# A change to a kernel

A Trainium2 kernel in raw Bass. Each change is traced through the code before it is run; then its result is given, and at the end why.

## The inputs

From the reference program:

~~~python
kernel_name = 'mk_xattn_seq_d4_seqx_r8_14e508'
~~~

The reference program's inputs, by name, type and shape:

~~~text
x: float32 [32, 64, 256]
ctx_2048: float32 [32, 64, 256]
mask_BxS2_bf1: bool [32, 64]
mask_BxS2_ik0: int32 [32, 64]
mask_1x1xSxS2_fc1: float32 [1, 1, 64, 64]
mask_Bx1xSxS2_ff1: float32 [32, 1, 64, 64]
L0_xattn_gamma: float32 [64]
L0_xattn_beta: float32 [64]
L0_xattn_Wq: float32 [512, 64]
L0_xattn_bq: float32 [512]
L0_xattn_Wkv: float32 [1024, 64]
L0_xattn_bkv: float32 [1024]
L0_xattn_Wo: float32 [64, 512]
L0_xattn_bo: float32 [64]
L1_xattn_Wq: float32 [256, 256]
L1_xattn_Wk: float32 [256, 256]
L1_xattn_Wv: float32 [256, 256]
L1_xattn_Wo: float32 [256, 256]
L1_xattn_ln_gamma: float32 [256]
L1_xattn_ln_beta: float32 [256]
L1_xattn_gate: float32 [1]
L2_xattn_q_w: float32 [256, 256]
L2_xattn_q_b: float32 [256]
L2_xattn_kv_w: float32 [256, 512]
L2_xattn_kv_b: float32 [512]
L2_xattn_out_w: float32 [256, 256]
L2_xattn_out_b: float32 [256]
L2_xattn_postnorm_w: float32 [256]
L2_xattn_mlp_w1: float32 [256, 1024]
L2_xattn_mlp_b1: float32 [1024]
L2_xattn_mlp_w2: float32 [1024, 256]
L2_xattn_mlp_b2: float32 [256]
L3_xattn_ln1_s: float32 [256]
L3_xattn_ln1_b: float32 [256]
L3_xattn_w_qkv: float32 [256, 768]
L3_xattn_b_qkv: float32 [768]
L3_xattn_w_ao: float32 [256, 256]
L3_xattn_b_ao: float32 [256]
L3_xattn_ln2_s: float32 [256]
L3_xattn_ln2_b: float32 [256]
L3_xattn_w_q: float32 [256, 256]
L3_xattn_b_q: float32 [256]
L3_xattn_w_kv: float32 [256, 512]
L3_xattn_b_kv: float32 [512]
L3_xattn_w_co: float32 [256, 256]
L3_xattn_b_co: float32 [256]
L3_xattn_ln3_s: float32 [256]
L3_xattn_ln3_b: float32 [256]
L3_xattn_w1: float32 [256, 1024]
L3_xattn_b1: float32 [1024]
L3_xattn_w2: float32 [1024, 256]
L3_xattn_b2: float32 [256]
~~~

## The kernel

This version passes the check below. Parts that the changes do not touch are left out, as marked.

~~~python
from contextlib import ExitStack
import numpy as np
import concourse.bass as bass
from concourse import mybir
F32 = mybir.dt.float32
F32R = mybir.dt.float32r
U8 = mybir.dt.uint8
I32 = mybir.dt.int32
ALU = mybir.AluOpType
ACT = mybir.ActivationFunctionType
AX = mybir.AxisListType
P = 128
NSEQ, S, D = 32, 64, 256
PAIRS = NSEQ // 2
KT = D // P
H0 = 8
HEADS, HD = 16, 16
HB = HEADS // KT
HID = 4 * D
MT = HID // P
NEG = -1.0e30
COLS = {}
# ... lines 23 to 28 left out
NCOLS = sum(n for _, n in COLS.values())
ROWS = ["l2_bo", "l2_b2", "l3_bao", "l3_bco", "l3_b2"]
WB = {"q0": (KT, D), "k0": (KT, D), "v0": (KT, D), "o0": (KT, D),
      "q1": (KT, D), "k1": (KT, D), "v1": (KT, D), "o1": (KT, D), "w1": (KT, HID), "w2": (MT, D)}
WC = dict(WB)
WCOLS = sum(a * b for a, b in WB.values())
def attention_fills(a, blocks):
    return ([(a, "s", f, c) for f in range(KT) for c in range(blocks)]
            + [x for f in range(KT) for x in [(a, "t", f, c) for c in range(blocks)] + [(a, "o", f)]]
            + [(a, "p")])
FILLS_B = (["xT", "nT0"] + [(0, "q"), (0, "k", 0), (0, "v", 0)] + attention_fills(0, 1) + ["x2T"]
           + [(1, "q"), (1, "k", 0), (1, "k", 1), (1, "v", 0), (1, "v", 1)] + attention_fills(1, 2)
           + ["nT1", "h0", "h1", "y"])
# ... lines 42 to 47 stand in the diff
    ctx = ExitStack()
    with ctx:
        sb = lambda name, shape, dt=F32: ctx.enter_context(nc.sbuf_tensor(name, shape, dt))
        bank = lambda name: ctx.enter_context(nc.psum_tensor(name, [P, 512], F32))
        sems = []
        def sem(name):
            sems.append(ctx.enter_context(nc.semaphore(name)))
            return sems[-1]
# ... lines 56 to 59 left out
        cols = sb("cols", [P, NCOLS])
        col = lambda name: cols[:, COLS[name][0]:COLS[name][0] + COLS[name][1]]
        gate = sb("gate", [P, 1])
        tanh_gate = sb("tanh_gate", [P, 1])
        bv_raw = sb("bv_raw", [S, H0])
# ... lines 65 to 68 left out
        out_bias0 = sb("out_bias0", [P, 1])
        wb = sb("wb", [P, WCOLS])
        wc = sb("wc", [P, WCOLS])
        def weights(tile, table):
            got, at = {}, 0
# ... lines 74 to 77 left out
        WBt, WCt = weights(wb, WB), weights(wc, WC)
        fold = sb("fold", [P, 20])
        FOLD = {"bk1": (0, KT), "bv1": (2, KT), "q3": (4, KT), "k3": (6, KT), "v3": (8, KT), "q4": (10, KT), "b1": (12, MT)}
        fcol = lambda name: fold[:, FOLD[name][0]:FOLD[name][0] + FOLD[name][1]]
# ... lines 82 to 107 stand in the diff
        rec_a = sb("rec_a", [P, 2, KT])
        x1 = sb("x1", [P, D])
        scores_bank = [bank("scores0"), bank("scores1")]
        transposed_bank = bank("transposed")
# ... lines 112 to 118 stand in the diff
            T = Stage()
            T.banks, T.fills, T.W = banks, {f: n for n, f in enumerate(fills)}, W
            t = lambda n, shape, dt=F32: sb(f"{name}_{n}", shape, dt)
            T.c = t("c", [P, D])
            T.stats, T.mv, T.eps, T.msq, T.rstd = t("stats", [P, 6]), t("mv", [P, 2]), t("eps", [P, 1]), t("msq", [P, 1]), t("rstd", [P, 1])
# ... lines 124 to 143 left out
        B = stage("b", [bank("b_bank0")], FILLS_B, 2, WBt)
        B.x2T = sb("b_x2T", [P, KT, P])
        C = stage("c", [bank("c_bank0"), bank("c_bank1")], FILLS_C, 1, WCt)
        def views(scratch, table):
            got, at = [], 0
# ... lines 149 to 152 left out
        rows, wq_raw, wk_raw, wo_raw = views(B.kblk[:, :, :, :, :, :].rearrange("p f c b h k -> p (f c b h k)"),
                                             ((P, len(ROWS), D), (P, H0, P), (P, H0, P), (S, H0, S)))
        wv_raw, spread = views(B.p[:, :, :].rearrange("p f k -> p (f k)"), ((S, H0, P), (P, 4 * KT, P)))
        spread = spread.rearrange("p (n k) q -> p n k q", k=KT)
# ... lines 157 to 162 left out
        m4_raw = sb("m4_raw", [P, S])
        m4_mul = sb("m4_mul", [P, S])
# ... lines 165 to 171 stand in the diff
            n = T.fills[name]
            i, k = n % len(T.banks), n // len(T.banks)
            if k:
                eng.wait_ge(T.free[i], k)
            return T.banks[i]
        def filled(T, ins, name):
            ins.then_inc(T.full[T.fills[name] % len(T.banks)], 1)
# ... lines 179 to 184 left out
        def bc(ap, axis, n):
            ap = ap.unsqueeze(axis)
            shape = list(ap.shape)
            shape[axis] = n
            return ap.to_broadcast(shape)
        mm = nc.tensor.matmul
        def load_a(sp, i):
# ... lines 192 to 211 stand in the diff
                sp.wait_ge(loaded, n)
                sp.sem_inc(setup["raw"], 1)
            @block.gpsimd
            def _(pool):
                pool.memset(ident[:, :], 0.0).then_inc(setup["zeros"], 1)
                pool.memset(head_mask[:, :], 1.0).then_inc(setup["zeros"], 1)
                pool.memset(mean_of_all[:, :], 1.0 / P).then_inc(setup["consts"], 1)
                pool.memset(minus_half[:, :], -0.5).then_inc(setup["consts"], 1)
                pool.memset(B.v[:, :, :, :, :, :], 0.0).then_inc(setup["consts"], 1)
                pool.memset(C.v[:, :, :, :, :, :], 0.0).then_inc(setup["consts"], 1)
                pool.wait_ge(setup["zeros"], 2)
                pool.affine_select(out=ident[:, :], in_=ident[:, :], compare_op=ALU.not_equal, fill=1.0,
                                   base=0, pattern=[[-1, P]], channel_multiplier=1).then_inc(setup["consts"], 1)
                pool.affine_select(out=head_mask[:, :], in_=head_mask[:, :], compare_op=ALU.is_ge, fill=0.0,
                                   base=0, pattern=[[-HD, HB]], channel_multiplier=1).then_inc(setup["zeros"], 1)
                pool.wait_ge(setup["zeros"], 3)
                pool.affine_select(out=head_mask[:, :], in_=head_mask[:, :], compare_op=ALU.is_ge, fill=0.0,
                                   base=HD - 1, pattern=[[HD, HB]], channel_multiplier=-1).then_inc(setup["consts"], 1)
            @block.tensor
            def _(pe):
                pe.wait_ge(setup["raw"], 1)
                for h in range(H0):
                    last = mm(scores_bank[0][:, h * S:(h + 1) * S], wv_raw[:, h, :], wo_raw[:, h, :], start=True, stop=True)
                last.then_inc(setup["mid_ps"], 1)
                for h in range(H0):
                    for half in range(2):
# ... lines 238 to 265 stand in the diff
                for n, (split, raw) in enumerate(((wq_split, wq_raw), (wk_split, wk_raw))):
                    dve.tensor_copy(split[:, :, :], raw[:, :, :]).then_inc(setup["step"], 1)
                    dve.wait_ge(setup["step"], n + 1)
                    dve.tensor_tensor(split[S:P, :, :], raw[S:P, :, :], split[S:P, :, :].bitcast(F32), ALU.subtract)
                dve.wait_ge(setup["mid_ps"], 2)
                dve.tensor_copy(wvo_hi[:, :], scores_bank[0][:, :]).then_inc(setup["step"], 1)
# ... lines 272 to 307 stand in the diff
                sp.dma_start(m1_raw[b * S:(b + 1) * S, :], dram["mask1"][bass.ds(2 * i + b, 1), :].rearrange("o k -> (o k)").partition_broadcast(S)).then_inc(loaded, 16)
                sp.dma_start(m2_raw[b * S:(b + 1) * S, :], dram["mask2"][bass.ds(2 * i + b, 1), :].rearrange("o k -> (o k)").partition_broadcast(S)).then_inc(loaded, 16)
            return 5 * 16
        def load_c(sp, i):
            sp.dma_start(C.c[:, :], dram["ctx"][pair(i)].rearrange("n c s -> (n c) s")).then_inc(loaded, 16)
            sp.dma_start(m4_raw[:, :], dram["mask4"][pair(i)].rearrange("n q k -> (n q) k")).then_inc(loaded, 16)
            return 2 * 16
        nc.all_engine_barrier(sems_to_clear=clear)
        def head_step(h, k=0.0):
            return 8 + 4.75 * h + k
        def pe_a():
            yield 1
            pe = nc.tensor
            pe.wait_ge(A["mv"], 2)
            mm(project_bank[:, 0:2], mean_of_all[:, :], mv_a[:, :, 0], start=True, stop=True).then_inc(A["mean_ps"], 1)
            yield 3
            pe.wait_ge(A["var"], 1)
            mm(project_bank[:, 2:4], mean_of_all[:, :], small_a[:, 3, :], start=True, stop=True).then_inc(A["var_ps"], 1)
            yield 6
            pe.wait_ge(A["csplit"], 1)
# ... lines 328 to 340 stand in the diff
                mm(project_bank[:, :], wq_split[:, h, :], x_hi[:, :, :], start=True, stop=False)
                mm(project_bank[:, :], wq_split[:, h, :], x_lo[:, :, :], start=False, stop=True).then_inc(A["q_ps"], 1)
            def project_keys(h):
                pe.wait_ge(A["q_lo"], h + 1)
                mm(project_bank[:, :], wk_split[:, h, :], c_hi[:, :, :], start=True, stop=False)
                mm(project_bank[:, :], wk_split[:, h, :], c_lo[:, :, :], start=False, stop=True).then_inc(A["k_ps"], 1)
            def score(h, n):
                pe.wait_ge(A["k_lo"], h + 1)
# ... lines 349 to 358 stand in the diff
                if n:
                    pe.wait_ge(A["pt0"], h + 1)
                elif h:
                    pe.wait_ge(A["pt1"], h)
                for qt in range(KT):
# ... lines 364 to 367 left out
            def attend(h):
                pe.wait_ge(A["pt0"], h + 1)
                pe.wait_ge(A["pt1"], h + 1)
                for kt in range(KT):
                    for n in range(2):
                        last = mm(attended_bank[n * S:(n + 1) * S, 0:D], v_a[:, n, kt, h * S:(h + 1) * S], pt_a[:, n, kt, :],
                                  start=h == 0 and kt == 0, stop=h == H0 - 1 and kt == KT - 1)
                last.then_inc(A["att"], 1)
            yield head_step(0)
            project(0)
            yield head_step(0, 0.5)
# ... lines 379 to 399 stand in the diff
            dve = nc.vector
            yield 0
            for n in range(2):
                dve.bn_stats(stats_a[:, n, :], x_dup[:, n, :]).then_inc(A["stats"], 1)
            dve.wait_ge(A["stats"], 2)
            for n in range(2):
                dve.bn_aggr(mv_a[:, n, :], stats_a[:, n, :]).then_inc(A["mv"], 1)
            yield 2
            mean, dev, sq, var, eps, scale, shift, bias = (small_a[:, j, :] for j in range(8))
            dve.wait_ge(A["mean_ps"], 1)
            dve.tensor_copy(mean, project_bank[:, 0:2]).then_inc(A["mean"], 1)
            dve.wait_ge(A["mean"], 1)
            dve.tensor_tensor(dev, mv_a[:, :, 0], mean, ALU.subtract).then_inc(A["dev"], 1)
            dve.wait_ge(A["dev"], 1)
            dve.tensor_tensor(sq, dev, dev, ALU.mult).then_inc(A["sq"], 1)
            dve.wait_ge(A["sq"], 1)
            dve.tensor_tensor(var, sq, mv_a[:, :, 1], ALU.add).then_inc(A["var"], 1)
            yield 4
            dve.wait_ge(A["chi"], 1)
# ... lines 419 to 424 stand in the diff
            dve.wait_ge(A["rstd"], 1)
            dve.tensor_scalar(scale, bias, col("l0_gamma"), None, ALU.mult).then_inc(A["scale"], 1)
            dve.wait_ge(A["scale"], 1)
            dve.tensor_tensor(shift, mean, scale, ALU.mult).then_inc(A["shift"], 1)
            dve.wait_ge(A["shift"], 1)
            dve.tensor_scalar(bias, shift, -1.0, col("l0_beta"), ALU.mult, ALU.add).then_inc(A["bias"], 1)
            dve.wait_ge(A["bias"], 1)
            for n in range(2):
# ... lines 433 to 449 stand in the diff
                dve.wait_ge(A["max"], 2 * h + n + 1)
                if h:
                    dve.wait_ge(A["exp"], 2 * h - 1 + n)
                dve.tensor_scalar(nmax_a[:, n, :], max_a[:, n, :], -(S ** -0.5), None, ALU.mult).then_inc(A["nmax"], 1)
            yield head_step(0, 0.25)
            low_queries(0)
            yield head_step(0, 0.75)
# ... lines 457 to 482 stand in the diff
            if b_runs:
                dve.wait_ge(B.full[0], 1)
                dve.wait_ge(B.s["res"], 1)
            dve.tensor_tensor(x1[:, :], attended_bank[:, 0:D], res_a[:, :], ALU.add).then_inc(A["x1"], 1)
        def act_a():
            act = nc.scalar
            yield 0
# ... lines 490 to 511 stand in the diff
                if h:
                    act.wait_ge(A["trans"], 2 * h - 1 + n)
                    act.wait_ge(A["rec"], 2 * h - 1 + n)
                for qt in range(KT):
                    last = act.activation(p_a[:, n, qt, :], scores_bank[n][:, qt * D:(qt + 1) * D], ACT.Exp, scale=S ** -0.5,
                                          bias=nmax_a[:, n, qt:qt + 1], accum_out=sum_a[:, n, qt:qt + 1])
                last.then_inc(A["exp"], 1)
            yield head_step(0, 0.25)
# ... lines 520 to 547 stand in the diff
            for h in range(H0):
                for n in range(2):
                    yield head_step(h, 2.25)
                    pool.wait_ge(A["rec"], 2 * h + n + 1)
                    for qt in range(KT):
                        last = pool.tensor_scalar(p_a[:, n, qt, :], p_a[:, n, qt, :], rec_a[:, n, qt:qt + 1], 1.0, ALU.mult, ALU.mult)
                    last.then_inc(A["prob"], 1)
# ... lines 555 to 558 left out
        B.blocks, C.blocks = (1, 2), (1, 1)
# ... lines 560 to 585 left out
        def pe_attention(T, a, base):
            pe, blocks = nc.tensor, T.blocks[a]
# ... lines 588 to 623 left out
        def dve_attention(T, a, base, masked):
            dve, blocks = nc.vector, T.blocks[a]
# ... lines 626 to 631 left out
            for f in range(KT):
                i = 2 * a + f + 1
                for c in range(blocks):
                    yield base + 1.5 + f + 0.5 * c
                    ps = wait_fill(T, dve, (a, "s", f, c))
                    ins = masked(c, ps[:, :].rearrange("p (h k) -> p h k", h=HB), view(f)[:, c, :, :])
# ... lines 638 to 675 left out
        def pool_keys(T, a, c, base, f):
            pool, blocks = nc.gpsimd, T.blocks[a]
# ... lines 678 to 684 left out
        def pool_attention(T, a, base, mask_add):
            pool, blocks = nc.gpsimd, T.blocks[a]
# ... lines 687 to 703 left out
            nc.gpsimd.tensor_tensor(T.res[:, :], src, row_bias[:, row, :], ALU.add).then_inc(T.s["res"], 1)
        def dve_norm(T, n, step, src, eps, rms=False):
# ... lines 706 to 711 left out
            mean, var = T.mv[:, 0:1], T.mv[:, 1:2]
            if rms:
                dve.scalar_tensor_tensor(T.msq[:, :], mean, mean, var, ALU.mult, ALU.add).then_inc(T.s["msq"], 1)
                dve.wait_ge(T.s["msq"], 1)
                var = T.msq[:, :]
            dve.tensor_scalar(T.eps[:, :], var, eps, None, ALU.add).then_inc(T.s["eps"], 1)
# ... lines 718 to 728 left out
            nc.gpsimd.tensor_tensor(T.rstd[:, :], T.eps[:, :], minus_half[:, 0:1], ALU.pow).then_inc(T.s["rstd"], 1)
# ... lines 730 to 746 left out
        def dve_bias(T, step, name, dst, bias):
# ... lines 748 to 750 left out
            ins = nc.vector.tensor_tensor(dst, ps[:, 0:n * P].rearrange("p (m t) -> p m t", t=P), bc(bias, 2, P), ALU.add)
            release(T, ins, name)
        def pe_mlp(T, n, step):
            pe = nc.tensor
            for half in range(2):
                yield step + 1.5 * half
                written(T, pe, f"nT{n}")
                ps = fill_bank(T, pe, f"h{half}")
                for m in range(MT // 2):
                    cols_ = slice((half * MT // 2 + m) * P, (half * MT // 2 + m + 1) * P)
# ... lines 761 to 771 stand in the diff
            for half in range(2):
                m = half * MT // 2
                yield from dve_bias(T, step + 0.7 + 1.5 * half, f"h{half}", T.hid[:, m:m + MT // 2, :], bias[:, m:m + MT // 2])
            yield step + 6
            ps = wait_fill(T, nc.vector, "y")
            nc.vector.wait_ge(T.s["res"], 3)
# ... lines 778 to 785 left out
        def pe_b():
# ... lines 787 to 815 left out
        def dve_b(c_runs):
# ... lines 817 to 841 left out
        def act_b():
            yield from act_copy(B, 1, "xT", B.xT[:, :, :], 2 * D)
            yield from act_norm(B, 0, 0)
            yield from act_copy(B, 3.8, (0, "q"), B.qT[:, :, :], D)
            yield from act_values(B, 0, 0, 4.8)
            yield from act_attention(B, 0, 5)
            yield from act_copy(B, 16.5, "x2T", B.x2T[:, :, :], D)
            for c in range(2):
                yield from act_values(B, 1, c, 18.8 + 0.5 * c)
            yield from act_attention(B, 1, 19)
            yield from act_norm(B, 1, 30)
            yield from act_mlp(B, 34)
        def pool_b():
            yield from pool_residual(B, 0, 0, x1[:, :], 0, lambda pool: None)
            yield from pool_norm(B, 0, 0)
            yield from pool_attention(B, 0, 5, None)
            yield from pool_residual(B, 1, 16.5, B.mid[:, 0, :], 1, lambda pool: written(B, pool, (0, "p")))
            yield from pool_attention(B, 1, 19, None)
            yield from pool_norm(B, 1, 30)
            yield from pool_residual(B, 2, 31.5, B.mid[:, 0, :], 2, lambda pool: written(B, pool, (1, "p")))
        def pe_c():
            pe = nc.tensor
            yield 0
            pe_transposes(C, "xT", [C.c])
            yield from pe_norm(C, 0, 0)
            yield 3.5
            written(C, pe, "nT0")
            pe_project_T(C, (0, "q"), C.W["q0"], C.xnT)
            yield 4
            pe_project_T(C, (0, "k", 0), C.W["k0"], C.xnT)
            yield 4.5
            pe_values(C, (0, "v", 0), C.W["v0"], C.xnT)
            yield from pe_attention(C, 0, 5)
            yield from pe_norm(C, 1, 16)
            yield 19.5
            written(C, pe, "nT1")
            pe_project_T(C, (1, "q"), C.W["q1"], C.xnT)
            yield 20
            written(C, pe, "xT")
            pe_project_T(C, (1, "k", 0), C.W["k1"], C.xT)
            yield 20.5
            pe_values(C, (1, "v", 0), C.W["v1"], C.xT)
            yield from pe_attention(C, 1, 21)
            yield from pe_norm(C, 2, 32)
            yield from pe_mlp(C, 2, 36)
        def dve_c():
# ... lines 888 to 906 left out
        def act_c():
            yield from act_copy(C, 1, "xT", C.xT[:, 0:KT, :], D)
            yield from act_norm(C, 0, 0)
            yield from act_values(C, 0, 0, 4.8)
            yield from act_attention(C, 0, 5)
            yield from act_norm(C, 1, 16)
            yield from act_values(C, 1, 0, 20.8)
            yield from act_attention(C, 1, 21)
            yield from act_norm(C, 2, 32)
            yield from act_mlp(C, 36)
        def pool_c():
            yield from pool_residual(C, 0, 0, x3[:, :], 3, lambda pool: None)
            yield from pool_norm(C, 0, 0)
            yield from pool_attention(C, 0, 5, self_add)
            yield from pool_residual(C, 1, 16.5, C.mid[:, 0, :], 4, lambda pool: written(C, pool, (0, "p")))
            yield from pool_norm(C, 1, 16)
            yield 20
            nc.gpsimd.wait_ge(C.s["mask"], 2)
# ... lines 925 to 947 stand in the diff
                        sp.sem_inc(stored, 16)
                    if b and a:
                        sp.wait_ge(B.full[0], 1)
                        sp.wait_ge(B.s["xn"], 1)
                        sp.wait_ge(B.s["mask"], 2)
                    if a:
                        n += load_b(sp, i)
                    if c and b:
                        sp.wait_ge(C.full[0], 1)
                        sp.wait_ge(C.s["mask"], 2)
                    if b:
                        n += load_c(sp, i - 1)
# ... lines 960 to 966 stand in the diff
                    if c:
# ... lines 968 to 983 stand in the diff
        body(2, True, True, True, store=False)
        with nc.Fori(3, PAIRS - 1) as i:
# ... lines 986 to 989 left out
        with nc.Block() as block:
            @block.sync
            def _(sp):
                sp.dma_start(out[pair(PAIRS - 1)].rearrange("n c s -> (n c) s"), y_out[:, :]).then_inc(stored, 16)
                sp.wait_ge(stored, 16)
# ... lines 995 to 999 left out
def kernel(**inputs):
# ... lines 1001 to 1004 left out
    col = lambda v: np.ascontiguousarray(v.reshape(-1, P).T)
# ... lines 1006 to 1037 left out
    dram = {n[3:]: nc.dram_tensor(n, a.shape, mybir.dt.from_np(a.dtype), kind="ExternalInput").ap() for n, a in arrays.items()}
# ... lines 1039 to 1042 left out
~~~

## The check

Each version is built for the chip and then run in the instruction-level simulator with its race detector on. The run must end, and the outputs must be finite and agree with the reference within bounds. A version can fail by a data race, a semaphore race, a deadlock, NaN or inf, wrong values, a read of memory that it has not written, or a refusal by the build. The simulator fills memory that was never written with NaN and refuses most reads of bytes that still belong to an earlier tile.

## Change 1, to the kernel above

~~~diff
--- before.py
+++ after.py
@@ -42,6 +42,26 @@
 FILLS_C = (["xT", "nT0"] + [(0, "q"), (0, "k", 0), (0, "v", 0)] + attention_fills(0, 1)
            + ["nT1"] + [(1, "q"), (1, "k", 0), (1, "v", 0)] + attention_fills(1, 1)
            + ["nT2", "h0", "h1", "y"])
+ORDER = {}
+LENGTH = {"a": 47.0, "b": 41.0, "c": 43.0, "s": 47.0}
+def weave(engine, programs):
+    if engine in ORDER and "s" not in programs:
+        for program in programs.values():
+            next(program)
+        for stage in ORDER[engine]:
+            if stage in programs:
+                next(programs[stage], None)
+        return
+    waiting = []
+    for name, program in programs.items():
+        waiting.append([next(program) / LENGTH[name], name, program])
+    while waiting:
+        first = min(waiting, key=lambda w: (w[0], w[1]))
+        step = next(first[2], None)
+        if step is None:
+            waiting.remove(first)
+        else:
+            first[0] = max(first[0], step / LENGTH[first[1]])
 class Stage:
     pass
 def build(nc, dram, out):
@@ -82,26 +102,24 @@
         row_bias = sb("row_bias", [P, 6, D])
         self_mul = sb("self_mul", [P, S])
         self_add = sb("self_add", [P, S])
-        self_raw = sb("self_raw", [P, S])
         x_dup = sb("x_dup", [P, 2, D])
         c_dup = sb("c_dup", [P, 2, D])
-        x_nat = sb("x_nat", [P, D])
         res_a = sb("res_a", [P, D])
         stats_a = sb("stats_a", [P, 2, 6])
         mv_a = sb("mv_a", [P, 2, 2])
         small_a = sb("small_a", [P, 8, 2])
-        xn_a = sb("xn_a", [P, 2, D])
         x_hi = sb("x_hi", [P, 2, D], F32R)
         x_lo = sb("x_lo", [P, 2, D], F32R)
         c_hi = sb("c_hi", [P, 2, D], F32R)
         c_lo = sb("c_lo", [P, 2, D], F32R)
-        c_split = sb("c_split", [P, 2, D], F32R)
-        q_split = sb("q_split", [P, 2, D], F32R)
-        k_hi = sb("k_hi", [P, 2, D], F32R)
-        k_lo = sb("k_lo", [P, 2, D], F32R)
+        q_split = sb("q_split", [P, 2, 2, D], F32R)
+        k_hi = sb("k_hi", [P, 2, 2, D], F32R)
+        k_lo = sb("k_lo", [P, 2, 2, D], F32R)
+        c_split = k_hi[:, 1, :, :]
         v_a = sb("v_a", [P, 2, KT, H0 * S])
         p_a = sb("p_a", [P, 2, KT, D])
         pt_a = sb("pt_a", [P, 2, KT, D])
+        xn_a = pt_a[:, 0, :, :]
         max_a = sb("max_a", [P, 2, KT])
         nmax_a = sb("nmax_a", [P, 2, KT])
         sum_a = sb("sum_a", [P, 2, KT])
@@ -112,7 +130,7 @@
         project_bank = bank("project")
         attended_bank = bank("attended")
         A = {n: sem("a_" + n) for n in (
-            "stats", "mv", "mean_ps", "mean", "dev", "sq", "var", "var_ps", "eps", "rstd", "scale", "shift", "bias",
+            "x_in",             "stats", "mv", "mean_ps", "mean", "dev", "sq", "var", "var_ps", "eps", "rstd", "scale", "shift", "bias",
             "norm", "xhi", "xlo", "chi", "clo", "csplit", "v_ps", "v_sb", "q_ps", "q_hi", "q_lo", "k_ps", "k_hi",
             "k_lo", "scores", "max", "nmax", "exp", "rec", "prob", "trans", "pt0", "pt1", "att", "res", "x1")}
         def stage(name, banks, fills, blocks, W):
@@ -165,7 +183,7 @@
         m4_add = sb("m4_add", [P, S])
         loaded = sem("loaded")
         stored = sem("stored")
-        setup = {n: sem("setup_" + n) for n in ("consts", "zeros", "raw", "fold_ps", "fold", "mid_ps", "mid", "step", "tanh", "scaled", "spread", "row_ps", "row")}
+        setup = {n: sem("setup_" + n) for n in ("consts", "zeros", "raw", "weights", "fold_ps", "fold", "mid_ps", "mid", "step", "tanh", "scaled", "spread", "row_ps", "row")}
         clear = range(min(s.num for s in sems), max(s.num for s in sems) + 1)
         assert len(clear) == len(sems)
         def fill_bank(T, eng, name):
@@ -192,20 +210,15 @@
             for dup in range(2):
                 sp.dma_start(x_dup[dup * S:(dup + 1) * S, :, :], dram["x"][pair(i)].rearrange("n c s -> c n s")).then_inc(loaded, 16)
                 sp.dma_start(c_dup[dup * S:(dup + 1) * S, :, :], dram["ctx"][pair(i)].rearrange("n c s -> c n s")).then_inc(loaded, 16)
-            sp.dma_start(x_nat[:, :], dram["x"][pair(i)].rearrange("n c s -> (n c) s")).then_inc(loaded, 16)
-            return 5 * 16
+            return 4 * 16
         def pair(i):
             return bass.ds(2 * i, 2)
         with nc.Block() as block:
             @block.sync
             def _(sp):
                 n = 0
-                for dst, src in ((cols[:, :], dram["cols"]), (rows[:, :, :], dram["rows"].partition_broadcast(P)),
-                                 (gate[:, :], dram["gate"].partition_broadcast(P)),
-                                 (wq_raw[:, :, :], dram["wq0"]), (wk_raw[:, :, :], dram["wk0"]),
-                                 (wv_raw[:, :, :], dram["wv0"]), (wo_raw[:, :, :], dram["wo0"]), (bv_raw[:, :], dram["bv0"]),
-                                 (self_raw[0:S, :], dram["self_mask"]), (self_raw[S:P, :], dram["self_mask"]),
-                                 (wb[:, :], dram["wb"]), (wc[:, :], dram["wc"])):
+                for dst, src in ((cols[:, :], dram["cols"]), (wq_raw[:, :, :], dram["wq0"]), (wk_raw[:, :, :], dram["wk0"]),
+                                 (wv_raw[:, :, :], dram["wv0"]), (wo_raw[:, :, :], dram["wo0"]), (bv_raw[:, :], dram["bv0"])):
                     sp.dma_start(dst, src).then_inc(loaded, 16)
                     n += 16
                 n += load_a(sp, 0)
@@ -238,28 +251,6 @@
                         last = mm(scores_bank[1][half * S:(half + 1) * S, 0:1], wo_raw[:, h, :], bv_raw[:, h:h + 1],
                                   start=h == 0, stop=h == H0 - 1)
                 last.then_inc(setup["mid_ps"], 1)
-                at = 0
-                for W, name, beta, n in ((WBt, "k0", "l1_b", KT), (WBt, "v0", "l1_b", KT), (WCt, "q0", "l3_b1n", KT),
-                                         (WCt, "k0", "l3_b1n", KT), (WCt, "v0", "l3_b1n", KT), (WCt, "q1", "l3_b2n", KT),
-                                         (WCt, "w1", "l3_b3n", MT)):
-                    for m in range(n):
-                        for k in range(KT):
-                            last = mm(project_bank[:, at:at + 1], W[name][:, k, m * P:(m + 1) * P], col(beta)[:, k:k + 1],
-                                      start=k == 0, stop=k == KT - 1)
-                        at += 1
-                last.then_inc(setup["fold_ps"], 1)
-                pe.wait_ge(setup["spread"], 4)
-                pe.wait_ge(setup["scaled"], 9)
-                for n, (W, name) in enumerate(((WBt, "o0"), (WBt, "o1"), (WCt, "o0"), (WCt, "o1"))):
-                    ps = (transposed_bank, attended_bank)[n % 2]
-                    for k in range(KT):
-                        last = mm(ps[:, (n // 2) * D:(n // 2 + 1) * D], spread[:, n, k, :], W[name][:, k, :],
-                                  start=k == 0, stop=k == KT - 1)
-                    last.then_inc(setup["row_ps"], 1)
-            @block.scalar
-            def _(act):
-                act.wait_ge(setup["raw"], 1)
-                nc.scalar.activation(tanh_gate[:, :], gate[:, :], ACT.Tanh).then_inc(setup["tanh"], 1)
             @block.vector
             def _(dve):
                 dve.wait_ge(setup["raw"], 1)
@@ -272,36 +263,6 @@
                 dve.wait_ge(setup["step"], 3)
                 dve.tensor_tensor(wvo_lo[:, :], scores_bank[0][:, :], wvo_hi[:, :].bitcast(F32), ALU.subtract)
                 dve.tensor_tensor(out_bias0[:, :], scores_bank[1][:, 0:1], col("l0_bo"), ALU.add)
-                dve.tensor_scalar(self_mul[:, :], self_raw[:, :], HD ** -0.5, None, ALU.mult)
-                dve.tensor_scalar(self_add[:, :], self_raw[:, :], 10000.0, -10000.0, ALU.mult, ALU.add)
-                dve.wait_ge(setup["fold_ps"], 1)
-                for name, base in (("bk1", None), ("bv1", None), ("q3", "l3_bqkv"), ("q4", "l3_bq"), ("b1", "l3_b1")):
-                    at = FOLD[name][0]
-                    n = 3 * KT if name == "q3" else FOLD[name][1]
-                    if base:
-                        ins = dve.tensor_tensor(fold[:, at:at + n], project_bank[:, at:at + n], col(base), ALU.add)
-                    else:
-                        ins = dve.tensor_copy(fold[:, at:at + n], project_bank[:, at:at + n])
-                    ins.then_inc(setup["fold"], 1)
-                dve.wait_ge(setup["fold"], 5)
-                for n, vec in enumerate((fcol("bv1"), col("l2_bv"), fcol("v3"), col("l3_bv"))):
-                    dve.tensor_copy(spread[:, n, :, :], bc(vec, 2, P)).then_inc(setup["spread"], 1)
-                dve.wait_ge(setup["tanh"], 1)
-                for W, name, g in ((WBt, "k0", "l1_g"), (WBt, "v0", "l1_g"), (WBt, "w1", "l2_post"), (WCt, "q0", "l3_g1"),
-                                   (WCt, "k0", "l3_g1"), (WCt, "v0", "l3_g1"), (WCt, "q1", "l3_g2"), (WCt, "w1", "l3_g3")):
-                    for k in range(KT):
-                        last = dve.tensor_scalar(W[name][:, k, :], W[name][:, k, :], col(g)[:, k:k + 1], None, ALU.mult)
-                    last.then_inc(setup["scaled"], 1)
-                dve.tensor_scalar(WBt["o0"], WBt["o0"], tanh_gate[:, :], None, ALU.mult).then_inc(setup["scaled"], 1)
-                dve.wait_ge(setup["row_ps"], 4)
-                for at, n, base in ((0, 0, None), (1, 1, "l2_bo"), (3, 2, "l3_bao"), (4, 3, "l3_bco")):
-                    ps = (transposed_bank, attended_bank)[n % 2][:, (n // 2) * D:(n // 2 + 1) * D]
-                    if base:
-                        dve.tensor_tensor(row_bias[:, at, :], ps, rows[:, ROWS.index(base), :], ALU.add)
-                    else:
-                        dve.tensor_copy(row_bias[:, at, :], ps)
-                dve.tensor_copy(row_bias[:, 2, :], rows[:, ROWS.index("l2_b2"), :])
-                dve.tensor_copy(row_bias[:, 5, :], rows[:, ROWS.index("l3_b2"), :])
         def load_b(sp, i):
             sp.dma_start(B.c[:, :], dram["ctx"][pair(i)].rearrange("n c s -> (n c) s")).then_inc(loaded, 16)
             for b in range(2):
@@ -328,13 +289,15 @@
             pe.wait_ge(A["eps"], 1)
             for n in range(2):
                 for kt in range(KT):
+                    if n or kt:
+                        yield 6
                     ps = (*scores_bank, transposed_bank, project_bank)[2 * n + kt]
                     lhs = c_split[:, n, kt * P:(kt + 1) * P]
                     mm(ps[:, :], lhs, wvo_hi[:, :], start=True, stop=False)
                     mm(ps[:, :], lhs, wvo_lo[:, :], start=False, stop=True).then_inc(A["v_ps"], 1)
-            pe.wait_ge(A["v_sb"], 4)
             def project(h):
                 if h == 0:
+                    pe.wait_ge(A["v_sb"], 4)
                     pe.wait_ge(A["xlo"], 1)
                 else:
                     pe.wait_ge(A["k_lo"], h)
@@ -349,10 +312,10 @@
                 if h:
                     pe.wait_ge(A["exp"], 2 * h - 1 + n)
                 for qt in range(KT):
-                    lhs = q_split[:, n, qt * P:(qt + 1) * P]
+                    lhs = q_split[:, h % 2, n, qt * P:(qt + 1) * P]
                     ps = scores_bank[n][:, qt * D:(qt + 1) * D]
-                    mm(ps, lhs, k_hi[:, n, :], start=True, stop=False)
-                    last = mm(ps, lhs, k_lo[:, n, :], start=False, stop=True)
+                    mm(ps, lhs, k_hi[:, h % 2, n, :], start=True, stop=False)
+                    last = mm(ps, lhs, k_lo[:, h % 2, n, :], start=False, stop=True)
                 last.then_inc(A["scores"], 1)
             def transpose(h, n):
                 pe.wait_ge(A["prob"], 2 * h + n + 1)
@@ -379,21 +342,27 @@
             project_keys(0)
             yield head_step(0, 1)
             score(0, 0)
+            yield head_step(0, 1)
             score(0, 1)
+            yield head_step(0, 1.2)
+            project(1)
+            yield head_step(0, 1.5)
+            project_keys(1)
             for h in range(H0):
                 if h + 1 < H0:
-                    yield head_step(h, 1.75)
-                    project(h + 1)
-                    yield head_step(h, 2.5)
-                    project_keys(h + 1)
+                    for n in range(2):
+                        yield head_step(h, 3 + 0.2 * n)
+                        score(h + 1, n)
                 yield head_step(h, 3.5)
                 transpose(h, 0)
+                if h + 2 < H0:
+                    yield head_step(h, 3.8)
+                    project(h + 2)
                 yield head_step(h, 4)
                 transpose(h, 1)
-                if h + 1 < H0:
-                    yield head_step(h, 4.75)
-                    score(h + 1, 0)
-                    score(h + 1, 1)
+                if h + 2 < H0:
+                    yield head_step(h, 4.6)
+                    project_keys(h + 2)
                 yield head_step(h, 5.25)
                 attend(h)
         def dve_a(b_runs):
@@ -419,6 +388,7 @@
             dve.tensor_tensor(c_lo[:, :, :], c_dup[:, :, :], c_hi[:, :, :].bitcast(F32), ALU.subtract).then_inc(A["clo"], 1)
             dve.tensor_copy(c_split[0:S, :, :], c_dup[0:S, :, :])
             dve.tensor_tensor(c_split[S:P, :, :], c_dup[S:P, :, :], c_hi[S:P, :, :].bitcast(F32), ALU.subtract).then_inc(A["csplit"], 1)
+            yield 4.2
             dve.wait_ge(A["var_ps"], 1)
             dve.tensor_scalar(eps, project_bank[:, 2:4], 1e-5, None, ALU.add).then_inc(A["eps"], 1)
             yield 5
@@ -433,17 +403,17 @@
                 dve.tensor_scalar(xn_a[:, n, :], x_dup[:, n, :], scale[:, n:n + 1], bias[:, n:n + 1], ALU.mult, ALU.add).then_inc(A["norm"], 1)
             yield 7
             dve.wait_ge(A["xhi"], 1)
-            dve.tensor_tensor(x_lo[:, :, :], xn_a[:, :, :], x_hi[:, :, :].bitcast(F32), ALU.subtract).then_inc(A["xlo"], 1)
+            dve.tensor_tensor(x_lo[:, :, :], xn_a, x_hi[:, :, :].bitcast(F32), ALU.subtract).then_inc(A["xlo"], 1)
             def low_queries(h):
                 dve.wait_ge(A["q_hi"], h + 1)
-                dve.scalar_tensor_tensor(q_split[S:P, :, :], project_bank[S:P, :], col("l0_bq")[S:P, h:h + 1],
-                                         q_split[S:P, :, :].bitcast(F32), ALU.add, ALU.subtract).then_inc(A["q_lo"], 1)
+                dve.scalar_tensor_tensor(q_split[S:P, h % 2, :, :], project_bank[S:P, :], col("l0_bq")[S:P, h:h + 1],
+                                         q_split[S:P, h % 2, :, :].bitcast(F32), ALU.add, ALU.subtract).then_inc(A["q_lo"], 1)
             def low_keys(h):
                 dve.wait_ge(A["k_hi"], h + 1)
-                if h:
-                    dve.wait_ge(A["scores"], 2 * h)
-                dve.scalar_tensor_tensor(k_lo[:, :, :], project_bank[:, :], col("l0_bk")[:, h:h + 1],
-                                         k_hi[:, :, :].bitcast(F32), ALU.add, ALU.subtract).then_inc(A["k_lo"], 1)
+                if h > 1:
+                    dve.wait_ge(A["scores"], 2 * (h - 1))
+                dve.scalar_tensor_tensor(k_lo[:, h % 2, :, :], project_bank[:, :], col("l0_bk")[:, h:h + 1],
+                                         k_hi[:, h % 2, :, :].bitcast(F32), ALU.add, ALU.subtract).then_inc(A["k_lo"], 1)
             def maxima(h, n):
                 dve.wait_ge(A["scores"], 2 * h + n + 1)
                 dve.tensor_reduce(max_a[:, n, :], scores_bank[n][:, :].rearrange("p (q k) -> p q k", q=KT), AX.X, ALU.max).then_inc(A["max"], 1)
@@ -457,26 +427,32 @@
             low_keys(0)
             yield head_step(0, 1.25)
             maxima(0, 0)
+            yield head_step(0, 1.25)
             maxima(0, 1)
+            yield head_step(0, 1.4)
+            low_queries(1)
+            yield head_step(0, 1.8)
+            low_keys(1)
             for h in range(H0):
-                yield head_step(h, 2)
                 for n in range(2):
+                    yield head_step(h, 2)
                     dve.wait_ge(A["exp"], 2 * h + n + 1)
                     dve.reciprocal(rec_a[:, n, :], sum_a[:, n, :]).then_inc(A["rec"], 1)
                 if h + 1 < H0:
-                    yield head_step(h, 2.25)
-                    low_queries(h + 1)
-                    yield head_step(h, 3)
-                    low_keys(h + 1)
+                    for n in range(2):
+                        yield head_step(h, 3.2 + 0.2 * n)
+                        maxima(h + 1, n)
+                if h + 2 < H0:
+                    yield head_step(h, 4)
+                    low_queries(h + 2)
                 yield head_step(h, 4.5)
                 dve.wait_ge(A["trans"], 2 * h + 2)
                 if h:
                     dve.wait_ge(A["att"], h)
                 dve.tensor_copy(pt_a[:, 1, :, :], transposed_bank[:, :].rearrange("p (k q) -> p k q", k=KT)).then_inc(A["pt1"], 1)
-                if h + 1 < H0:
+                if h + 2 < H0:
                     yield head_step(h, 5)
-                    maxima(h + 1, 0)
-                    maxima(h + 1, 1)
+                    low_keys(h + 2)
             yield head_step(H0, 2)
             dve.wait_ge(A["att"], H0)
             dve.wait_ge(A["res"], 1)
@@ -490,22 +466,23 @@
             act.activation(c_hi[:, :, :], c_dup[:, :, :], ACT.Copy).then_inc(A["chi"], 1)
             yield 6
             act.wait_ge(A["norm"], 2)
-            act.activation(x_hi[:, :, :], xn_a[:, :, :], ACT.Copy).then_inc(A["xhi"], 1)
+            act.activation(x_hi[:, :, :], xn_a, ACT.Copy).then_inc(A["xhi"], 1)
             for n in range(2):
                 for kt in range(KT):
+                    yield 6.2
                     act.wait_ge(A["v_ps"], 2 * n + kt + 1)
                     act.activation(v_a[:, n, kt, :], (*scores_bank, transposed_bank, project_bank)[2 * n + kt][:, :], ACT.Copy).then_inc(A["v_sb"], 1)
             def high_queries(h):
                 act.wait_ge(A["q_ps"], h + 1)
-                if h:
-                    act.wait_ge(A["scores"], 2 * h)
-                act.activation(q_split[:, :, :], project_bank[:, :].rearrange("p (n s) -> p n s", n=2), ACT.Identity,
+                if h > 1:
+                    act.wait_ge(A["scores"], 2 * (h - 1))
+                act.activation(q_split[:, h % 2, :, :], project_bank[:, :].rearrange("p (n s) -> p n s", n=2), ACT.Identity,
                                bias=col("l0_bq")[:, h:h + 1]).then_inc(A["q_hi"], 1)
             def high_keys(h):
                 act.wait_ge(A["k_ps"], h + 1)
-                if h:
-                    act.wait_ge(A["scores"], 2 * h)
-                act.activation(k_hi[:, :, :], project_bank[:, :].rearrange("p (n s) -> p n s", n=2), ACT.Identity,
+                if h > 1:
+                    act.wait_ge(A["scores"], 2 * (h - 1))
+                act.activation(k_hi[:, h % 2, :, :], project_bank[:, :].rearrange("p (n s) -> p n s", n=2), ACT.Identity,
                                bias=col("l0_bk")[:, h:h + 1]).then_inc(A["k_hi"], 1)
             def exponentials(h, n):
                 act.wait_ge(A["nmax"], 2 * h + n + 1)
@@ -520,28 +497,35 @@
             high_queries(0)
             yield head_step(0, 0.75)
             high_keys(0)
+            yield head_step(0, 1.3)
+            high_queries(1)
             yield head_step(0, 1.5)
             exponentials(0, 0)
+            yield head_step(0, 1.5)
             exponentials(0, 1)
+            yield head_step(0, 1.7)
+            high_keys(1)
             for h in range(H0):
-                if h + 1 < H0:
-                    yield head_step(h, 2)
-                    high_queries(h + 1)
-                    yield head_step(h, 2.75)
-                    high_keys(h + 1)
                 yield head_step(h, 3.75)
                 act.wait_ge(A["trans"], 2 * h + 1)
                 if h:
                     act.wait_ge(A["att"], h)
                 act.activation(pt_a[:, 0, :, :], transposed_bank[:, :].rearrange("p (k q) -> p k q", k=KT), ACT.Copy).then_inc(A["pt0"], 1)
+                if h + 2 < H0:
+                    yield head_step(h, 3.9)
+                    high_queries(h + 2)
                 if h + 1 < H0:
-                    yield head_step(h, 5.5)
-                    exponentials(h + 1, 0)
-                    exponentials(h + 1, 1)
+                    for n in range(2):
+                        yield head_step(h, 4.1 + 0.4 * n)
+                        exponentials(h + 1, n)
+                if h + 2 < H0:
+                    yield head_step(h, 4.8)
+                    high_keys(h + 2)
         def pool_a():
             pool = nc.gpsimd
             yield 0
-            pool.tensor_scalar(res_a[:, :], x_nat[:, :], out_bias0[:, :], 1.0, ALU.add, ALU.mult).then_inc(A["res"], 1)
+            pool.wait_ge(A["x_in"], 16)
+            pool.tensor_scalar(res_a[:, :], res_a[:, :], out_bias0[:, :], 1.0, ALU.add, ALU.mult).then_inc(A["res"], 1)
             yield 4.5
             pool.wait_ge(A["eps"], 1)
             pool.tensor_tensor(small_a[:, 7, :], small_a[:, 4, :], minus_half[:, :], ALU.pow).then_inc(A["rstd"], 1)
@@ -761,11 +745,12 @@
                     for k in range(KT):
                         last = mm(ps[:, m * P:(m + 1) * P], T.W["w1"][:, k, cols_], T.xnT[:, k, :], start=k == 0, stop=k == KT - 1)
                 filled(T, last, f"h{half}")
-            yield step + 4
-            ps = fill_bank(T, pe, "y")
             for m in range(MT):
                 if m % (MT // 2) == 0:
+                    yield step + 4 + 1.5 * (m > 0)
                     pe.wait_ge(T.s["hid"], 2 * m // MT + 1)
+                    if m == 0:
+                        ps = fill_bank(T, pe, "y")
                 last = mm(ps[:, 0:D], T.hid[:, m, :], T.W["w2"][:, m, :], start=m == 0, stop=m == MT - 1)
             filled(T, last, "y")
         def dve_mlp(T, step, bias, dst, ready):
@@ -925,23 +910,93 @@
             yield from pool_attention(C, 1, 21, m4_add)
             yield from pool_residual(C, 2, 32.5, C.mid[:, 1, :], 5, lambda pool: written(C, pool, (1, "p")))
             yield from pool_norm(C, 2, 32)
-        LENGTH = {"a": 47.0, "b": 41.0, "c": 43.0}
-        def weave(*stages):
-            waiting = []
-            for name, program in stages:
-                waiting.append([next(program) / LENGTH[name], name, program])
-            while waiting:
-                first = min(waiting, key=lambda w: (w[0], w[1]))
-                step = next(first[2], None)
-                if step is None:
-                    waiting.remove(first)
+        def load_s(sp):
+            for dst, src in ((wb[:, :], dram["wb"]), (wc[:, :], dram["wc"]), (rows[:, :, :], dram["rows"].partition_broadcast(P)),
+                             (gate[:, :], dram["gate"].partition_broadcast(P)),
+                             (self_mul[0:S, :], dram["self_mask"]), (self_mul[S:P, :], dram["self_mask"])):
+                sp.dma_start(dst, src).then_inc(setup["weights"], 16)
+        WEIGHTS = 6 * 16
+        row_banks = C.banks
+        def pe_s():
+            pe = nc.tensor
+            at = 0
+            for n, (W, name, beta, blocks) in enumerate((
+                    (WBt, "k0", "l1_b", KT), (WBt, "v0", "l1_b", KT), (WCt, "q0", "l3_b1n", KT), (WCt, "k0", "l3_b1n", KT),
+                    (WCt, "v0", "l3_b1n", KT), (WCt, "q1", "l3_b2n", KT), (WCt, "w1", "l3_b3n", MT))):
+                yield 20 + 0.5 * n
+                pe.wait_ge(setup["weights"], WEIGHTS)
+                for m in range(blocks):
+                    for k in range(KT):
+                        last = mm(B.banks[0][:, at:at + 1], W[name][:, k, m * P:(m + 1) * P], col(beta)[:, k:k + 1],
+                                  start=k == 0, stop=k == KT - 1)
+                    at += 1
+            last.then_inc(setup["fold_ps"], 1)
+            for n, (W, name) in enumerate(((WBt, "o0"), (WBt, "o1"), (WCt, "o0"), (WCt, "o1"))):
+                yield 41 + 0.5 * n
+                pe.wait_ge(setup["spread"], 4)
+                pe.wait_ge(setup["scaled"], 9)
+                ps = row_banks[n % 2]
+                for k in range(KT):
+                    last = mm(ps[:, (n // 2) * D:(n // 2 + 1) * D], spread[:, n, k, :], W[name][:, k, :],
+                              start=k == 0, stop=k == KT - 1)
+                last.then_inc(setup["row_ps"], 1)
+        def act_s():
+            yield 22
+            nc.scalar.wait_ge(setup["weights"], WEIGHTS)
+            nc.scalar.activation(tanh_gate[:, :], gate[:, :], ACT.Tanh).then_inc(setup["tanh"], 1)
+        def dve_s():
+            dve = nc.vector
+            yield 22
+            dve.wait_ge(setup["weights"], WEIGHTS)
+            dve.tensor_scalar(self_add[:, :], self_mul[:, :], 10000.0, -10000.0, ALU.mult, ALU.add).then_inc(setup["step"], 1)
+            dve.wait_ge(setup["step"], 1)
+            dve.tensor_scalar(self_mul[:, :], self_mul[:, :], HD ** -0.5, None, ALU.mult)
+            yield 25
+            dve.wait_ge(setup["fold_ps"], 1)
+            for name, base in (("bk1", None), ("bv1", None), ("q3", "l3_bqkv"), ("q4", "l3_bq"), ("b1", "l3_b1")):
+                at = FOLD[name][0]
+                n = 3 * KT if name == "q3" else FOLD[name][1]
+                if base:
+                    ins = dve.tensor_tensor(fold[:, at:at + n], B.banks[0][:, at:at + n], col(base), ALU.add)
                 else:
-                    first[0] = max(first[0], step / LENGTH[first[1]])
+                    ins = dve.tensor_copy(fold[:, at:at + n], B.banks[0][:, at:at + n])
+                ins.then_inc(setup["fold"], 1)
+            yield 26
+            dve.wait_ge(setup["fold"], 5)
+            for n, vec in enumerate((fcol("bv1"), col("l2_bv"), fcol("v3"), col("l3_bv"))):
+                dve.tensor_copy(spread[:, n, :, :], bc(vec, 2, P)).then_inc(setup["spread"], 1)
+            for n, (W, name, g) in enumerate(((WBt, "k0", "l1_g"), (WBt, "v0", "l1_g"), (WBt, "w1", "l2_post"), (WCt, "q0", "l3_g1"),
+                               (WCt, "k0", "l3_g1"), (WCt, "v0", "l3_g1"), (WCt, "q1", "l3_g2"), (WCt, "w1", "l3_g3"))):
+                yield 27 + 1.5 * n
+                for k in range(KT):
+                    last = dve.tensor_scalar(W[name][:, k, :], W[name][:, k, :], col(g)[:, k:k + 1], None, ALU.mult)
+                last.then_inc(setup["scaled"], 1)
+            yield 39
+            dve.wait_ge(setup["tanh"], 1)
+            dve.tensor_scalar(WBt["o0"], WBt["o0"], tanh_gate[:, :], None, ALU.mult).then_inc(setup["scaled"], 1)
+            yield 46
+            dve.wait_ge(setup["row_ps"], 4)
+            for at, n, base in ((0, 0, None), (1, 1, "l2_bo"), (3, 2, "l3_bao"), (4, 3, "l3_bco")):
+                ps = row_banks[n % 2][:, (n // 2) * D:(n // 2 + 1) * D]
+                if base:
+                    dve.tensor_tensor(row_bias[:, at, :], ps, rows[:, ROWS.index(base), :], ALU.add)
+                else:
+                    dve.tensor_copy(row_bias[:, at, :], ps)
+            dve.tensor_copy(row_bias[:, 2, :], rows[:, ROWS.index("l2_b2"), :])
+            dve.tensor_copy(row_bias[:, 5, :], rows[:, ROWS.index("l3_b2"), :])
+        def running(runs, **programs):
+            return {name: program() for name, program in programs.items() if name in runs}
         def body(i, a, b, c, load_next=True, store=True):
+            first = not b and not c
+            runs = "a" * a + "b" * b + "c" * c + "s" * first
             with nc.Block() as block:
                 @block.sync
                 def _(sp):
                     n = 0
+                    if a:
+                        sp.dma_start(res_a[:, :], dram["x"][pair(i)].rearrange("n c s -> (n c) s")).then_inc(A["x_in"], 16)
+                    if first:
+                        load_s(sp)
                     if c and store:
                         sp.dma_start(out[pair(i - 3)].rearrange("n c s -> (n c) s"), y_out[:, :]).then_inc(stored, 16)
                     elif c:
@@ -960,7 +1015,6 @@
                     if a and load_next:
                         sp.wait_ge(A["csplit"], 1)
                         sp.wait_ge(A["norm"], 2)
-                        sp.wait_ge(A["res"], 1)
                         n += load_a(sp, i + 1)
                     if n:
                         sp.wait_ge(loaded, n)
@@ -968,16 +1022,16 @@
                         sp.wait_ge(stored, 16)
                 @block.gpsimd
                 def _(pool):
-                    weave(*[("a", pool_a())] * a, *[("b", pool_b())] * b, *[("c", pool_c())] * c)
+                    weave("pool", running(runs, a=pool_a, b=pool_b, c=pool_c))
                 @block.tensor
                 def _(pe):
-                    weave(*[("a", pe_a())] * a, *[("b", pe_b())] * b, *[("c", pe_c())] * c)
+                    weave("pe", running(runs, a=pe_a, b=pe_b, c=pe_c, s=pe_s))
                 @block.scalar
                 def _(act):
-                    weave(*[("a", act_a())] * a, *[("b", act_b())] * b, *[("c", act_c())] * c)
+                    weave("act", running(runs, a=act_a, b=act_b, c=act_c, s=act_s))
                 @block.vector
                 def _(dve):
-                    weave(*[("a", dve_a(b))] * a, *[("b", dve_b(c))] * b, *[("c", dve_c())] * c)
+                    weave("dve", running(runs, a=lambda: dve_a(b), b=lambda: dve_b(c), c=dve_c, s=dve_s))
             nc.all_engine_barrier(sems_to_clear=clear)
         body(0, True, False, False)
         body(1, True, True, False)
~~~

### Trace

1. The hunks in the diff's order.
 - `ORDER`, `LENGTH`, `weave`: issue order per engine, now module level, with a stage "s".
 - Buffers: `self_raw`, `x_nat` go; `xn_a` becomes `pt_a[:, 0]`; `c_split` becomes `k_hi[:, 1]`; `q_split`, `k_hi`, `k_lo` gain a slot axis of 2.
 - Semaphores: `x_in` and `weights` are added.
 - Setup block: DMAs of wb, wc, rows, gate and the mask leave it, with the fold, tanh, scaling and row work.
 - `pe_a`, `dve_a`, `act_a`: finer yields; projections run two heads ahead.
 - `pool_a`: residual in place in `res_a`.
 - `pe_mlp`: `fill_bank` for "y" after the first `hid` wait, and a yield in mid accumulation.
 - `load_s`, `pe_s`, `act_s`, `dve_s`, run in body(0); B bank 0 and C's two banks used.
 - `body`: res DMA at the start; the `res` wait before `load_a` removed.

2. `weave`. `ORDER` is empty, so the sorted path always runs. The key `(w[0], w[1])` and `max` are as before. `running` calls only the programs named in `runs`; `first = not b and not c` holds for body(0). The printed later calls have b and c true; the calls at 986 to 989 are left out.

3. Space per partition. Removed: 256 + 1024 + 2048 + 2048 = 5376 bytes. Added: three times 2048 = 6144. Net growth is 768 bytes; the total cannot be formed. PSUM banks are 2 scores, transposed, project, attended, 1 B, 2 C: eight, unchanged.

4. Is `c_split` overwritten while the PE reads it? DVE writes it and increments `csplit`; the PE value matmuls read it. The first other writer of slot 1 is `high_keys(1)` on ScalarE, after `k_ps` 2. ScalarE has itself waited for `v_ps` 4, after the last matmul on it. `high_keys(0)` and `low_keys(0)` use slot 0. The next body's write lies behind the all-engine barrier. The view is F32R `[P, 2, D]`, as the old tile was. Closed.

5. Is `xn_a` overwritten while read? Readers are `x_hi` on ScalarE and `x_lo` on DVE (`xlo`). `pt_a[:, 0]` is first written after `trans` 1. That comes from prob, rec, exp, nmax, scores, k_lo and so on back to `project(0)`, which waits `xlo` 1. `xlo` itself follows `xhi` 1. `KT` = 2, so the shape is `[P, 2, D]`. The order is transitive over semaphores.

6. Slot reuse. `high_queries(h)` for h > 1 waits scores 2(h-1). Head h-2 brings scores to 2(h-2)+2 = 2(h-1), which matches. h=2: 2; h=5: 8; h=7: 12. `high_keys` and `low_keys` have the same guard. `low_queries` follows `q_hi` h+1. `score(h, n)` reads slot h%2 of all three; its `k_lo` h+1 wait implies `k_hi` and, through `project_keys`, `q_lo`.

7. `project_bank` is still single. `project(h)` waits `k_lo` h, so the previous keys are evacuated; `project_keys(h)` waits `q_lo` h+1, so queries are out. The fourth value result is also there: `project(0)` now waits `v_sb` 4. The value matmuls come after `eps` 1, so the mean and variance columns have been read. No two engines meet in that bank.

8. `scores_bank[n]`: score(h, n) waits exp 2h-1+n, exactly the count of exp(h-1, n); that exp follows nmax, which follows max. `p_a`: exp(h, n) waits trans 2h-1+n. `rec_a`: rec(h, n) follows exp(h, n), which follows trans(h-1, n), which follows prob(h-1, n). `sum_a` is guarded by rec 2h-1+n. `transposed_bank` keeps its pt0/pt1 waits. Earlier maxima change none of these.

9. Does the new order deadlock? Offsets inside head h, one later head being +4.75:
 - PE: score(h+1) 3, 3.2; transpose(h,0) 3.5; project(h+2) 3.8; transpose(h,1) 4; keys(h+2) 4.6; attend 5.25.
 - DVE: rec 2; max(h+1) 3.2, 3.4; low_q(h+2) 4; pt1 4.5; low_k(h+2) 5.
 - ACT: pt0 3.75; high_q(h+2) 3.9; exp(h+1) 4.1, 4.5; high_k(h+2) 4.8. Pool: prob 2.25.
 score(h+1) needs low_k(h+1) at 0.25 and exp(h) at -0.25 at the latest. rec needs the same exp. exp(h+1,0) at 4.1 needs nmax 3.2 and trans 3.5; exp(h+1,1) at 4.5 needs nmax 3.4 and trans 4. pt0 needs attend(h-1) at 0.5. Each producer is earlier.
 Prologue: project(1) 1.2 after low_k(0) 0.75; high_q(1) 1.3, low_q(1) 1.4, keys(1) 1.5, high_k(1) 1.7, low_k(1) 1.8; score(1, 0) at 3. At h=6 no project(8); at h=7 only transposes and attend. Counts end at 8 for q_ps and k_ps, 16 for scores. No cycle.

10. Before the heads: var_ps at PE 3, csplit at DVE 4, eps 4.2, rstd on Pool 4.5, norm 5, value matmuls and xhi 6, value copies 6.2, xlo 7, project(0) 8. Forward throughout.

11. `res_a`. The DMA increments `x_in` by 16 and Pool waits 16 before the in-place add. The previous reader, the `x1` add, is behind the barrier. `out_bias0` comes from the setup block. The dropped `res` wait guarded only `x_nat`, now gone. `csplit` and `norm` 2 still cover the readers of `c_dup` and `x_dup`; ScalarE's read of `c_dup` is covered by `chi`.

12. `load_s`: six DMAs, 6 * 16 = 96 = `WEIGHTS`, and PE, ACT and DVE each wait for the full count before their reads. The Trainium skill's DMA page says only the full increment means all data landed; none of these waits is partial. `rows` sits in `B.kblk` and `spread` in `B.p`; stage B does not run in body(0). `load_b` writes `B.c` and raw masks, separate tiles in the printed lines.

13. Fold. PE writes columns 0 to 19 of B bank 0 (six times 2 plus 8 = 20), each column finished before the next starts, so the bank-wide clearing of written bits described in the Trainium skill's PSUM page loses no partial sum. DVE waits `fold_ps`, then reads. Weight scaling comes after that wait, so PE read the unscaled weights as intended.

14. `scaled` count: eight table entries plus `o0` gives 9, the PE wait. `spread` is 4, `fold` 5, `row_ps` 4. Row results use halves of each C bank in finished groups. Steps: fold 20 to 23, tanh 22, fold read 25, spread 26, scaling 27 to 37.5, o0 39, row matmuls 41 to 42.5, row read 46. All forward.

15. `self_mul` is DMA'd, read for `self_add`, which raises `step` to 1; that is waited for before the in-place multiply. `step` was cleared by the barrier after setup. The stage bodies read the results after another barrier.

16. `pe_mlp`: m=0 waits hid 1, then takes bank "y"; m=4 waits 2*4//8+1 = 2. Other stages' matmuls may fall between, but into other banks, and no later fill of the same stage precedes `filled`. DVE consumes y at step+6, after 5.5. The h1 bank is released around step+2.2, before y needs it. `attended_bank` likewise keeps its group alone.

17. Weighing: no fault was found in order, counts, aliasing or values. The riskiest new access is `high_keys(1)` writing over `c_split`; the `v_ps` 4 wait on ScalarE closes it. Residual risk lies in omitted lines and the 768 bytes. The forecast is a pass.

Verdict before the run: it passes the check (chance of passing: 88 in 100).

### Result

The version passed the check.

## Why change 1 passed

A near version failed with a data race:

~~~text
PsumBankConflict: PSUM bank conflict (core 0): DVE READ(project) and the earlier PE WRITE(project) both use PSUM bank 3, partitions 0-31, and nothing orders them: the earlier instruction is PE instruction #176 and engine DVE is only synchronized with PE instructions through #162.
Prior Instruction I-436 :  PE Matmult out=[dt.float32@project_set:[[512, 128], [1, 512]]] in=[dt.float32r@x_lo_set:[[512, 128], [1, 512]], dt.float32r@wq_split_set+640:[[1024, 128], [1, 128]]] start_tensor_calc=False stop_tensor_calc=True tile_size=(128, 128) tile_position=(0, 0)  update:S[a_q_ps]++1
[cut]
~~~

From that version to this one:

~~~diff
--- before.py
+++ after.py
@@ -958,7 +958,7 @@
                 n = 3 * KT if name == "q3" else FOLD[name][1]
                 if base:
-                    ins = dve.tensor_tensor(fold[:, at:at + n], project_bank[:, at:at + n], col(base), ALU.add)
+                    ins = dve.tensor_tensor(fold[:, at:at + n], B.banks[0][:, at:at + n], col(base), ALU.add)
                 else:
-                    ins = dve.tensor_copy(fold[:, at:at + n], project_bank[:, at:at + n])
+                    ins = dve.tensor_copy(fold[:, at:at + n], B.banks[0][:, at:at + n])
                 ins.then_inc(setup["fold"], 1)
             yield 26
~~~

The easiest place to break was the fold work, moved from the setup block, where only setup matmuls used `project_bank`, into body(0), where stage a uses it for every head. In this version `pe_s` writes the fold columns to `B.banks[0][:, at:at + 1]` and `dve_s` reads `B.banks[0][:, at:at + n]` after `dve.wait_ge(setup["fold_ps"], 1)`. Stage b does not run in body(0), so that bank has no other user there.

In the near version the two DVE reads still named `project_bank`. The message reports a DVE read of `project` that nothing orders against the write of it by PE instruction #176. That matmul takes `x_lo` and `wq_split` at offset 640 = 5 * 128, so it is the second matmul of `project(5)`. The weave key puts the fold read at 25 and `project(5)` at 8 + 4.75 * 3 + 3.8 = 26.05, both divided by 47. `fold_ps` orders the fold matmuls, not that later projection, and DVE was synchronized with PE only through #162. Those reads would also have taken query or key projections in place of the fold sums.

The deciding rule, from the message and the Trainium skill's PSUM page, is that two engines on one bank and quadrant must be ordered.

On a chip. No chip run of this version is shown, and a pass in the simulator leaves that open.

The trace in hindsight. The forecast was right. Step 13, with step 12's fact that stage B does not run in body(0), decided it: writer and reader share B bank 0 under `fold_ps`. Step 7 adds that `project_bank` carries ordered stage-a accesses only, which the near version's message shows to be necessary.

One step has a false statement. Step 2: "The printed later calls have b and c true"; the diff prints `body(1, True, True, False)`, so c is false there. `first` is still false, because b is true.

The recounted 768 bytes, 20 fold columns and nine `scaled` increments hold. The pass settles the doubt over space for the build. Step 3's open total and step 2's calls at 986 to 989 rested on left-out lines.

To carry over. When setup work moves into a block that runs beside a pipeline stage, check for each moved PSUM result that its matmul and every read of it name the same bank, and that no concurrent stage uses that bank without a wait between them.
